# A change to a kernel

A Trainium2 kernel in raw Bass. Each change is traced through the code before it is run; then its result is given, and at the end why.

## The inputs

The reference program's inputs, by name, type and shape:

~~~text
x: float32 [2, 512, 256]
ctx_1024: float32 [2, 1024, 256]
mask_BxS2_if0: int32 [2, 1024]
g_xattn: float32 [4]
g_ffn: float32 [4]
L0_xattn_Wk: float32 [256, 256]
L0_xattn_bk: float32 [256]
L0_xattn_Wv: float32 [256, 256]
L0_xattn_bv: float32 [256]
L0_xattn_Wq: float32 [256, 256]
L0_xattn_bq: float32 [256]
L0_xattn_Woff: float32 [80, 256]
L0_xattn_boff: float32 [80]
L0_xattn_Wo: float32 [256, 256]
L0_xattn_bo: float32 [256]
L0_ffn_rhs: float32 [256, 256]
L1_xattn_Wq: float32 [16, 256, 8]
L1_xattn_Wk: float32 [16, 256, 8]
L1_xattn_Wv: float32 [16, 256, 8]
L1_xattn_Wo: float32 [128, 256]
L1_ffn_Wg: float32 [256, 8]
L1_ffn_bg: float32 [8]
L1_ffn_W1: float32 [8, 256, 1024]
L1_ffn_W2: float32 [8, 1024, 256]
L2_xattn_Wq: float32 [256, 256]
L2_xattn_bq: float32 [256]
L2_xattn_Wk: float32 [256, 256]
L2_xattn_bk: float32 [256]
L2_xattn_Wv: float32 [256, 256]
L2_xattn_bv: float32 [256]
L2_xattn_Wo: float32 [256, 256]
L2_xattn_bo: float32 [256]
L2_ffn_w1_w: float32 [1024, 256]
L2_ffn_w1_s: float32 [1024]
L2_ffn_w2_w: float32 [1024, 256]
L2_ffn_w2_s: float32 [1024]
L2_ffn_h1_w: float32 [1024, 1024]
L2_ffn_h1_s: float32 [1024]
L2_ffn_h2_w: float32 [1024, 1024]
L2_ffn_h2_s: float32 [1024]
L2_ffn_w3_w: float32 [256, 1024]
L2_ffn_w3_s: float32 [256]
L3_xattn_Wq: float32 [256, 32]
L3_xattn_bq: float32 [32]
L3_xattn_Wk: float32 [256, 32]
L3_xattn_bk: float32 [32]
L3_xattn_Wv: float32 [256, 32]
L3_xattn_bv: float32 [32]
L3_xattn_Wo: float32 [32, 256]
L3_xattn_bo: float32 [256]
L3_ffn_W_r: float32 [256, 256]
L3_ffn_W_k: float32 [256, 256]
L3_ffn_W_v: float32 [256, 256]
L3_ffn_mu_r: float32 [256]
L3_ffn_mu_k: float32 [256]
~~~

## The kernel

This version passes the check below. Parts that the changes do not touch are left out, as marked.

~~~python
from contextlib import ExitStack
import concourse.bass as bass
from concourse import mybir
F32 = mybir.dt.float32
BF16 = mybir.dt.bfloat16
F32R = mybir.dt.float32r
I32 = mybir.dt.int32
ALU = mybir.AluOpType
ACT = mybir.ActivationFunctionType
AX = mybir.AxisListType
P = 128
D = 256
DC = D // P
B = 2
S = 512
M = 1024
T = B * S
NT = T // P
QT = S // P
CT = B * M
NCT = CT // P
CH = 512
# ... lines 23 to 27 left out
WIN = 8
# ... lines 29 to 31 left out
ATT = {1: (16, 8, 256 ** -0.5), 2: (16, 16, 0.25), 3: (8, 4, 1.0 / float(32.0 ** 0.5))}
HG = 4
KT = M // P
# ... lines 35 to 48 left out
def keys_and_queries(gi):
    layer = lambda i: next(l for l in ATT if i < GROUP0[l + 1])
# ... lines 51 to 64 left out
CTX_SLOT = 4
# ... lines 66 to 70 left out
PBUFS = 4
# ... lines 72 to 75 left out
def schedule(l):
# ... lines 77 to 79 left out
    for b in range(B - 1):
        first = (b + 1) * batch * KT + CTX_SLOT + 1
# ... lines 82 to 118 left out
E_MOE, F_MOE = 8, 1024
# ... lines 120 to 124 left out
UP_PER_BANK = CH // CAP
MOE_BUFS = 3
F_GLU = 1024
NF = F_GLU // P
GC = F_GLU
UP_FS = GC // (2 * DC * P)
UP_CHUNKS = NF // UP_FS
W3_CHUNKS = NF * D // GC
GLU_HALF = list(range(UP_CHUNKS + 2 * NF))
# ... lines 134 to 140 stand in the diff
    c = GLU_ORDER[n]
    return glu_half(n) * BLOCKS + ((c + 1) * UP_FS if c < UP_CHUNKS else NF + c + 1 - UP_CHUNKS)
def glu_buffer(n):
    return sum(c < W3_FIRST for c in GLU_ORDER[:n]) % 2
def build(nc, io):
    with ExitStack() as ctx:
        def sb(name, shape, dt=F32):
            return ctx.enter_context(nc.sbuf_tensor(name, shape, dt))
        def sem(name):
            return ctx.enter_context(nc.semaphore(name))
        st_bank = [ctx.enter_context(nc.psum_tensor(f"st_bank{i}", [P, 2, CH], F32)) for i in range(2)]
        bank = [st_bank[i // 2][:, i % 2, :] for i in range(4)]
        bank += [ctx.enter_context(nc.psum_tensor(f"bank{i}", [P, CH], F32))[:, :] for i in range(4, 8)]
# ... lines 154 to 158 left out
        x = sb("x", [P, NT, D])
        xn = sb("xn", [P, NT, D])
        xnT = sb("xnT", [P, DC, T])
# ... lines 162 to 167 stand in the diff
        onesb = sb("onesb", [P, P], BF16)
        zero_row = sb("zero_row", [P, D // 2])
        before = sb("before", [P, P], BF16)
        bnst = sb("bnst", [P, NT, 6])
        mv = sb("mv", [P, NT, 2])
        rstd = sb("rstd", [P, NT])
        minus_half = sb("minus_half", [P, NT])
        tgx = sb("tgx", [P, 4])
        tgf = sb("tgf", [P, 4])
        gx = sb("gx", [P, 4])
        gf = sb("gf", [P, 4])
# ... lines 179 to 181 left out
        g_a = [[sb(f"g_a{i}{j}", [P, NF, CH], F32R) for j in range(2)] for i in range(2)]
        g_w = [[sb(f"g_w{i}{j}", [P, GC], F32R) for j in range(2)] for i in range(2)]
        g_w3 = [sb(f"g_w3{j}", [P, NF, D], F32R) for j in range(2)]
        GLU_WORDS = 4 * NF * CH + 4 * GC + 2 * NF * D
        arena_rest = sb("arena_rest", [P, ARENA - GLU_WORDS])
        class Region:
            def __init__(self, at=0):
                self.at = at
            def take(self, shape, dt=F32):
                n = 1
                for s in shape:
                    n *= s
                words = n if dt in (F32, I32) else (n + 1) // 2
                ap = arena[:, self.at:self.at + words]
                self.at += words
                assert self.at <= ARENA, self.at
                if dt != F32:
                    ap = ap.bitcast(dt)
                if len(shape) == 2:
                    ap = ap.rearrange("p (a b) -> p a b", a=shape[0])
                elif len(shape) == 3:
                    ap = ap.rearrange("p (a b c) -> p a b c", a=shape[0], b=shape[1])
                elif len(shape) == 4:
                    ap = ap.rearrange("p (a b c d) -> p a b c d", a=shape[0], b=shape[1], c=shape[2])
                return ap
        w = {}
        for l in ATT:
            e = ATT[l][0] * ATT[l][1]
            w[l] = dict(
                q=sb(f"wq{l}", [P, DC, e]), o=sb(f"wo{l}", [min(e, P), (e + P - 1) // P, D]),
                bq=sb(f"bq{l}", [min(e, P), (e + P - 1) // P]) if l > 1 else None,
                bo=sb(f"bo{l}", [1, D]) if l > 1 else None)
        vaug = {l: sb(f"vaug{l}", [P, NCT, ATT[l][0], ATT[l][1] + 1]) for l in ATT}
        wo0 = sb("wo0", [P, DC, D])
        bo0 = sb("bo0", [1, D])
        chain_dve, chain_act, chain_pool = sem("chain_dve"), sem("chain_act"), sem("chain_pool")
# ... lines 218 to 221 left out
        kv0_mm, kv0_evac, kv0_ready = sem("kv0_mm"), sem("kv0_evac"), sem("kv0_ready")
        table_written = [sem(f"table_written{i}") for i in range(4)]
# ... lines 224 to 230 stand in the diff
        gen_ld, gen_used, gen_chain = sem("gen_ld"), sem("gen_used"), sem("gen_chain")
        ctxn_ready, ctxT_mm, ctxT_ready = sem("ctxn_ready"), sem("ctxT_mm"), sem("ctxT_ready")
        out_mm, x_ready = sem("out_mm"), sem("x_ready")
# ... lines 234 to 256 left out
        unit_yT, unit_turn, over_yT, over_turn = (sem(n) for n in ("unit_yT", "unit_turn", "over_yT", "over_turn"))
        unit_st = [sem(f"unit_st{i}") for i in range(2)]
# ... lines 259 to 264 stand in the diff
        stored = sem("stored")
        var_ready, rstd_ready = sem("var_ready"), sem("rstd_ready")
# ... lines 267 to 270 left out
        a_pr = [r.take([CH]) for _ in range(PBUFS)]
        a_ph = [[r.take([CH], BF16) for _ in range(3)] for _ in range(PBUFS)]
        l0_from = r.at
        w0kv_at = r.at
        a_w0kv = r.take([DC, 2 * D])
        a_bkv = r.take([2 * D])
        w0q_at = r.at
# ... lines 278 to 282 left out
        kv0_at = r.at
# ... lines 284 to 293 left out
        a_cov, a_gpos, a_gwrap = r.take([4]), r.take([WIN]), r.take([WIN])
        ctx0 = xn
        end_l0 = r.at
# ... lines 297 to 304 left out
        assert HK * WIN <= DC * (D + HK)
        a_gW = Region(kv0_at).take([HK, WIN])
        gwin = xnT[:, :, :].rearrange("p c t -> p (c t)").rearrange("p (j e) -> p j e", j=WIN)
        a_mask = a_prod[0]
        a_iref = a_W[:, 0].rearrange("p a j -> p (a j)").bitcast(I32)
        a_ref = a_W[:, 1].rearrange("p a j -> p (a j)")
# ... lines 311 to 316 stand in the diff
        prob = [r.take([HG, S]) for _ in range(3)]
# ... lines 318 to 320 left out
        pvs = xnT[:, 1, CH:2 * CH]
        rsum = r.take([QT, HG])
        qf = [r.take([CH]) for _ in range(2)]
        qr = [r.take([CH]) for _ in range(2)]
        qph = [[r.take([CH], BF16) for _ in range(3)] for _ in range(2)]
        after_att = r.at
# ... lines 327 to 341 left out
        over_n, over_end = sums[0][:, E_MOE:], sums[3][:, E_MOE:]
# ... lines 343 to 348 stand in the diff
        assert r.at <= after_att
        r = Region(GLU_WORDS)
        assert r.at >= after_att
        g_raw = [r.take([GC]) for _ in range(GLU_RAW)]
        gsc = r.take([4, NF])
        gs3 = r.take([D])
        g_tmp = [r.take([CH]) for _ in range(2)]
        g_silu = [r.take([CH]) for _ in range(2)]
# ... lines 357 to 367 left out
        assert r.at <= kv0_at + 4 * 2 * D
        i8xq, i8xT = r.take([NT, D], BF16), r.take([DC, T], BF16)
        i8xr, i8xsc, i8sc_bc = r.take([NT]), r.take([NT]), r.take([D])
        assert r.at <= kv0_at + 4 * 2 * D + NT * D
# ... lines 372 to 377 left out
            def link(self, ins):
                self.n += 1
                ins.then_inc(self.s, 1)
                self.eng.wait_ge(self.s, self.n)
# ... lines 382 to 384 left out
        def _(sp):
            def ld(dst, src, s):
                sp.dma_start(dst, src).then_inc(s, 16)
# ... lines 388 to 439 left out
            sp.wait_ge(flag_ready, 1)
# ... lines 441 to 497 left out
            def moe_loads():
                sp.wait_ge(x_ready, 3 * NT)
# ... lines 500 to 526 left out
                sp.sem_inc(units_done, 1)
            def glu_chunk_load(n):
                sp.dma_start(g_raw[n % GLU_RAW], io["glu_w"][GLU_ORDER[n]]).then_inc(glu_raw[n % GLU_RAW], 16)
            def glu_first_loads():
                sp.wait_ge(x_ready, 4 * NT)
# ... lines 532 to 536 left out
            def glu_loads():
                for n in range(GLU_RAW, len(GLU_ORDER)):
                    sp.wait_ge(glu_split, n - GLU_RAW + 1)
                    glu_chunk_load(n)
            def mix_loads():
                sp.wait_ge(x_ready, 7 * NT)
# ... lines 543 to 546 left out
            sp.wait_ge(x_ready, 2 * NT)
# ... lines 548 to 558 left out
            for t in range(NT):
                sp.wait_ge(x_ready, 8 * NT - NT + t + 1)
# ... lines 561 to 563 left out
        def _(pool):
# ... lines 565 to 569 left out
            pool.memset(onesf[:], 1.0).then_inc(consts_ready, 1)
# ... lines 571 to 612 left out
            def shift_rows(l):
                for g in range(NGROUPS[l]):
                    gi = GROUP0[l] + g
                    if g == 0:
                        pool.wait_ge(x_ready, 2 * l * NT)
# ... lines 618 to 643 left out
        def _(act):
            ch = Chain(act, chain_act)
            def ln_evac(stage):
                for i in range(4):
                    c, h = i % 2, i // 2
                    act.wait_ge(xnT_mm, LN_AT[stage] * 4 + i + 1)
                    act.activation(xnT[:, c, h * CH:(h + 1) * CH], bank[i], ACT.Copy).then_inc(xnT_ready, 1)
            def ctx_evac(l, width):
                n, ec = min(P, width), max(1, width // P)
                for i in range(2 * ec):
                    c, h = i % ec, i // ec
                    act.wait_ge(ctxT_mm, CTX_BANKS0[l] + i + 1)
                    act.activation(xnT[0:n, c, h * CH:(h + 1) * CH], bank[i][0:n, :], ACT.Copy).then_inc(ctxT_ready, 1)
            def kv0_store(t):
                b, i = t // KT, t % KT
                act.wait_ge(kv0_ready, t + 1)
                src = a_kv0[t % 4]
                act.dma_start(kv_table[b, BACK + i * P:BACK + (i + 1) * P, :], src).then_inc(table_written[t % 4], 16)
                if i < QT:
                    n = min(P, ROWS - (BACK + M + i * P))
                    act.dma_start(kv_table[b, BACK + M + i * P:BACK + M + i * P + n, :], src[0:n]).then_inc(table_written[t % 4], 16)
                if i == KT - 1:
                    act.dma_start(kv_table[b, 0:BACK, :], src[P - BACK:P]).then_inc(table_written[t % 4], 16)
# ... lines 667 to 675 left out
            def row_weights(t):
                act.wait_ge(dist_ready, t + 1)
                act.activation(a_W[:, t], a_W[:, t], ACT.Relu, bias=onesf[:, 0:1]).then_inc(w_ready, 1)
# ... lines 679 to 681 left out
            for c in range(DC):
                for h in range(2):
                    act.wait_ge(qT0_mm, 2 * c + h + 1)
                    act.activation(a_qT0[:, c, h * CH:(h + 1) * CH], bank[QT_BANKS[2 * c + h]], ACT.Identity, bias=a_bq0T[:, c:c + 1]).then_inc(qT0_ready, 1)
# ... lines 686 to 701 left out
            def store_parts(k):
                l, n, c, q = chunk_of(k)
                act.wait_ge(prepk_lo, k + 1)
                for i in range(3):
                    act.dma_start(kparts[l][i, c * P:c * P + n, q * CH:(q + 1) * CH], a_ph[k % PBUFS][i][0:n]).then_inc(prep_st[k % PBUFS], 16)
            def prepare(k):
# ... lines 708 to 713 left out
                src, dst = bank[2 + k % 2][0:n, :], a_ph[k % PBUFS][0][0:n]
# ... lines 715 to 739 left out
            def i8_evac():
# ... lines 741 to 745 left out
                for i in range(4):
                    c, h = i % 2, i // 2
                    act.wait_ge(i8_tr, DC + i + 1)
                    act.activation(i8xT[:, c, h * CH:(h + 1) * CH], bank[i][:, 0:CH // 2].bitcast(BF16), ACT.Copy).then_inc(i8_qT, 1)
            i8_evac()
            def q_store(l, k):
# ... lines 752 to 754 left out
                for i in range(3):
                    act.dma_start(qparts[l][i, c * P:c * P + n, q * CH:(q + 1) * CH], qph[k % 2][i][0:n]).then_inc(qp_st[k % 2], 16)
            def attention(l):
# ... lines 758 to 774 left out
                for step in schedule(l):
# ... lines 776 to 795 left out
                    elif step[0] == "heads":
                        _, (b, c), place = step
                        act.wait_ge(ctxT_mm, CTX_BANKS0[l] + b * EC[l] + c + 1)
                        act.activation(xnT[0:n, c, b * CH:(b + 1) * CH], bank[TURN_BANKS[place % 3]][0:n, :], ACT.Copy).then_inc(ctxT_ready, 1)
# ... lines 800 to 805 left out
            def hidden(n, up, ready, down):
                for i in range(ups):
                    act.wait_ge(up, n * ups + i + 1)
                    if n >= 2 and i == 0:
# ... lines 810 to 817 stand in the diff
                for j in range(OVER):
# ... lines 819 to 822 left out
            act.wait_ge(glu_ld, 16 * 5)
            for a in range(2 * BLOCKS):
                layer, f = a // NF % 3, a % NF
                act.wait_ge(glu_mm, a + 1)
                if a >= 2:
                    act.wait_ge(act_split, a - 1)
                if layer == 0:
                    ins = act.activation(g_silu[a % 2], bank[f % 2], ACT.Silu, scale=gsc[:, 0, f:f + 1])
                else:
                    ins = act.activation(g_tmp[a % 2], bank[4 + f % 2], ACT.Gelu, scale=gsc[:, 1 + layer, f:f + 1])
                ins.then_inc(glu_act, 1)
# ... lines 834 to 836 left out
            for i in range(B * DC):
                h, c = i // DC, i % DC
                act.wait_ge(rk_mm, i + 1)
                act.activation(kact[:, c, h * CH:(h + 1) * CH], bank[i], ACT.Relu).then_inc(rk_act, 1)
# ... lines 841 to 844 left out
        def _(pe):
            def transposes(src, dst_sem, base, width, ready, ready0):
# ... lines 847 to 854 left out
            def project_out(stage, wmat, width, bias, l):
                n, ec = min(P, width), max(1, width // P)
                for t in range(NT):
                    if t % QT == 0:
                        pe.wait_ge(ctxT_ready, CTX_BANKS0[l] + (t // QT + 1) * ec)
                    if t >= 2:
                        pe.wait_ge(x_ready, stage * NT + t - 1)
# ... lines 862 to 866 left out
                    ins.then_inc(out_mm, 1)
            def kv0_products(first, last):
                for t in range(first, last):
# ... lines 870 to 873 left out
                    for c in range(DC):
                        ins = pe.matmul(bank[4 + t % 2], ctxT[:, c, t * P:(t + 1) * P], a_w0kv[:, c, :], start=(c == 0), stop=(c == DC - 1))
# ... lines 876 to 882 left out
            for c in range(DC):
                for h in range(2):
                    for i in range(DC):
                        ins = pe.matmul(bank[QT_BANKS[2 * c + h]], a_w0q[:, i, c * P:(c + 1) * P], xnT[:, i, h * CH:(h + 1) * CH], start=(i == 0), stop=(i == DC - 1))
# ... lines 887 to 894 left out
            for t in range(NT):
                o = q0_bank(t)
                for i in range(DC):
# ... lines 898 to 906 stand in the diff
                l, n, c, q = chunk_of(k)
                if k >= 2:
                    pe.wait_ge(prepk_rest, k - 1)
                for i in range(DC):
                    ins = pe.matmul(bank[2 + k % 2][0:n, :], a_wkv[l][:, i, c * P:c * P + n], ctxT[:, i, q * CH:(q + 1) * CH], start=(i == 0), stop=(i == DC - 1))
                ins.then_inc(prepk_mm, 1)
                for l in ATT:
# ... lines 914 to 917 left out
                    for i in range(DC):
                        ins = pe.matmul(o, ctxT[:, i, k * P:(k + 1) * P], a_wkv[l][:, i, EW[l]:2 * EW[l]], start=(i == 0), stop=(i == DC - 1 and l == 1))
                    if l > 1:
                        ins = pe.matmul(o, onesf[0:1, :], a_bv[l][0:1, 0:EW[l]], start=False, stop=True)
# ... lines 922 to 932 left out
            pe.wait_ge(x_ready, NT)
# ... lines 934 to 944 left out
            for t in range(NT):
                if t % QT == 0:
                    pe.wait_ge(i8_qT, DC + 1 + (t // QT + 1) * DC)
                if t >= 2:
                    pe.wait_ge(x_ready, NT + t - 1)
                for c in range(DC):
                    ins = pe.matmul(bank[4 + t % 2][:, 0:D], i8xT[:, c, t * P:(t + 1) * P], i8wT[:, c, :], start=(c == 0), stop=(c == DC - 1))
                ins.then_inc(out_mm, 1)
            def attention(l):
# ... lines 954 to 1026 left out
                def output(which, place):
# ... lines 1028 to 1030 left out
                    for j in range(2):
# ... lines 1032 to 1037 left out
                        ins.then_inc(out_mm, 1)
# ... lines 1039 to 1075 left out
            pe.matmul(bank[5][:, 0:NT * E_MOE], onesf[:], mskd.rearrange("p t e -> p (t e)"), start=True, stop=True).then_inc(den_mm, 1)
# ... lines 1077 to 1128 left out
            over = pe.value_load(over_i[0:1, OVER:OVER + 1], min_val=0, max_val=1)
            with pe.If(over):
                pe.wait_ge(unit_y, E_MOE)
                for j in range(OVER):
                    pe.wait_ge(over_w, 48 * (j + 1))
                    unit_transposes(j, unit_in[:, 0], over_tr, over_xT)
# ... lines 1135 to 1187 stand in the diff
            pe.wait_ge(fin_ld, 16 * 5)
            for i in range(B * DC):
# ... lines 1190 to 1192 left out
                for k in range(DC):
                    ins = pe.matmul(bank[i], mwk[:, k, c * P:(c + 1) * P], xk[:, k, h * CH:(h + 1) * CH], start=(k == 0), stop=(k == DC - 1))
# ... lines 1195 to 1210 left out
        def _(dve):
            ch = Chain(dve, chain_dve)
            def statistics(stage, t):
                dve.wait_ge(x_ready, (stage - 1) * NT + t + 1)
                return dve.bn_stats(bnst[:, t, :], x[:, t, :])
            def normalise(stage):
                if stage:
                    ch.link(statistics(stage, NT - 1))
                else:
                    dve.wait_ge(ld_x, 16)
                    for t in range(NT):
                        ins = dve.bn_stats(bnst[:, t, :], x[:, t, :])
                    ch.link(ins)
                for t in range(NT):
                    ins = dve.bn_aggr(mv[:, t, :], bnst[:, t, :])
                ins.then_inc(var_ready, 1)
                dve.wait_ge(var_ready, stage + 1)
                dve.wait_ge(rstd_ready, stage + 1)
                for t in range(NT):
                    dve.tensor_scalar(xn[:, t, :], x[:, t, :], mv[:, t, 0:1], rstd[:, t:t + 1], ALU.subtract, ALU.mult).then_inc(xn_ready, 1)
            def add_out(stage, tg, banks=4):
                for t in range(NT):
                    dve.wait_ge(out_mm, OUT_AT[stage] * NT + t + 1)
                    dve.scalar_tensor_tensor(x[:, t, :], bank[banks + t % 2][:, 0:D], tg, x[:, t, :], ALU.mult, ALU.add).then_inc(x_ready, 1)
# ... lines 1235 to 1250 left out
            tt = a_t.rearrange("p t k -> p (t k)")
# ... lines 1252 to 1260 left out
            for b, h in halves:
                ins = dve.tensor_scalar(tt[:, h], u[:, h], a_rlen[:, b:b + 1], MAGIC, ALU.mult, ALU.add)
            ch.link(ins)
            for b, h in halves:
                ins = dve.tensor_scalar(tt[:, h], tt[:, h], -MAGIC, a_msum[:, b:b + 1], ALU.add, ALU.mult)
            ch.link(ins)
            ch.link(dve.tensor_tensor(u, u, tt, ALU.subtract))
            for b, h in halves:
                ins = dve.tensor_scalar(tt[:, h], u[:, h], a_msum[:, b:b + 1], 0.0, ALU.mult, ALU.is_lt)
            ch.link(ins)
            for b, h in halves:
                ins = dve.scalar_tensor_tensor(u[:, h], tt[:, h], a_msum[:, b:b + 1], u[:, h], ALU.mult, ALU.add)
# ... lines 1273 to 1278 left out
            ch.link(dve.tensor_scalar(tt, tt, float(BACK), None, ALU.add))
            ch.link(dve.tensor_scalar(a_wrap, tt, float(M // 2), float(-M), ALU.is_ge, ALU.mult))
# ... lines 1281 to 1288 stand in the diff
                dve.scalar_tensor_tensor(W, W, -1.0, W, ALU.mult, ALU.min).then_inc(dist_ready, 1)
            def scores0(prod, S_out):
                return dve.tensor_reduce(S_out.rearrange("p h j -> p j h"), prod.rearrange("p j (h d) -> p j h d", h=H0), AX.X, ALU.add)
# ... lines 1292 to 1297 left out
            def rest(k):
# ... lines 1299 to 1302 left out
                src, dst, hi = bank[2 + k % 2][0:n, :], a_pr[k % PBUFS][0:n], a_ph[k % PBUFS][0][0:n]
                if l == 1:
                    ins = dve.tensor_tensor(dst, src, hi, ALU.subtract)
                else:
                    ins = dve.scalar_tensor_tensor(dst, src, a_bk[l][0:n, c:c + 1], hi, ALU.add, ALU.subtract)
                ins.then_inc(prepk_rest, 1)
            def kv0_rows(first, last):
                for t in range(first, last):
# ... lines 1311 to 1318 left out
            for t in range(NT):
# ... lines 1320 to 1325 left out
                ch.link(dve.tensor_reduce(a_sc[:, t, :], a_tmp, AX.X, ALU.add))
                kv0_rows(min(NCT, KT + 2 + 2 * t), min(NCT, KT + 4 + 2 * t))
                if t >= REST_LAG:
# ... lines 1329 to 1335 stand in the diff
            gen_links = [0]
            def general(loop0, use):
                with dve.If(uncovered):
                    for i in range(4):
                        dve.wait_ge(table_written[i], 16 * table_dmas(NCT - 4 + i))
                    if loop0 == 0:
                        dve.sem_inc(gen_used, 1)
                    for t in range(NT):
                        def link(ins):
                            gen_links[0] += 1
                            ins.then_inc(gen_chain, 1)
                            dve.wait_ge(gen_chain, gen_links[0])
                        link(dve.tensor_copy(a_gpos, a_pos[:, t, :]))
                        first = gen_links[0]
                        with dve.Fori(1, M // WIN) as s:
                            done = [0]
                            def step(ins):
                                done[0] += 1
                                ins.then_inc(gen_chain, 1)
                                dve.wait_ge(gen_chain, (s - 1) * GEN_LINKS + (first + done[0]))
# ... lines 1356 to 1388 left out
            def sum_rows(t):
                dve.wait_ge(prod_ready, NT + t + 1)
                dve.tensor_reduce(ctx0[:, t, :], a_prod[t % 2].rearrange("p j e -> p e j"), AX.X, ALU.add).then_inc(prodV_used, 1)
            dve.wait_ge(kv0_mm, NCT)
            def window_weights(t):
# ... lines 1394 to 1398 left out
                dve.tensor_reduce(a_A[t % 3], a_tmp.rearrange("p (h k) j -> p h j k", h=H0), AX.X, ALU.add).then_inc(attw_ready, 1)
# ... lines 1400 to 1412 left out
            dve.sem_inc(ctxn_ready, NT)
# ... lines 1414 to 1437 left out
            for t in range(NT):
                dve.wait_ge(out_mm, OUT_AT[1] * NT + t + 1)
                ch.link(dve.scalar_tensor_tensor(xn[:, t, :], bank[4 + t % 2][:, 0:D], i8xsc[:, t:t + 1], i8sc_bc, ALU.mult, ALU.mult))
                dve.scalar_tensor_tensor(x[:, t, :], xn[:, t, :], tgf[:, 0:1], x[:, t, :], ALU.mult, ALU.add).then_inc(x_ready, 1)
                if t:
                    statistics(2, t - 1)
            def attention(l):
                H, dh, _ = ATT[l]
                n = min(P, EW[l])
                def split_queries(first, last):
                    for k in range(QCH0[l] + first, QCH0[l] + last):
                        dve.wait_ge(qp_evac, k + 1)
                        hi, mid, lo = qph[k % 2]
                        ch.link(dve.tensor_tensor(qr[k % 2][0:n], qf[k % 2][0:n], hi[0:n], ALU.subtract))
                        ch.link(dve.tensor_copy(mid[0:n], qr[k % 2][0:n]))
                        dve.tensor_tensor(lo[0:n], qr[k % 2][0:n], mid[0:n], ALU.subtract).then_inc(qp_split, 1)
# ... lines 1454 to 1457 left out
                def reduce_half(uu, place):
# ... lines 1459 to 1464 left out
                    dve.tensor_reduce(mxh[gi % 2][:, col, hf:hf + 1], bank[TURN_BANKS[place % 3]], AX.X, ALU.max).then_inc(max_red, 1)
                    if uu % HALVES == HALVES - 1:
# ... lines 1467 to 1469 left out
                        dve.tensor_reduce(mxg[gi % 2], mxh[gi % 2], AX.X, ALU.max).then_inc(max_fin, 1)
# ... lines 1471 to 1485 left out
                for step in schedule(l):
# ... lines 1487 to 1494 left out
                    elif step[0] == "out":
                        _, (b, i), place = step
                        t = b * QT + 2 * i
                        dve.wait_ge(out_mm, OUT_AT[2 * l] * NT + t + 2)
                        dve.scalar_tensor_tensor(x[:, t:t + 2, :], bank[TURN_BANKS[place % 3]].rearrange("p (j d) -> p j d", j=2), tgx[:, l:l + 1],
                                                 x[:, t:t + 2, :], ALU.mult, ALU.add).then_inc(x_ready, 2)
# ... lines 1501 to 1534 left out
            for i in range(3):
                src = sums[i][:, E_MOE - 2 ** i:2 * E_MOE - 2 ** i]
# ... lines 1537 to 1554 left out
            ch.link(dve.tensor_reduce(gate_tok, gate, AX.X, ALU.add))
            dve.tensor_scalar(gate_tok, gate_tok, float(T), tgf[:, 1:2], ALU.mult, ALU.mult).then_inc(gate_ready, 1)
            for j in range(OVER):
                ins = dve.tensor_scalar(over_cmp[:, j], over_end, j + 0.5, None, ALU.is_lt)
            ch.link(ins)
            ch.link(dve.tensor_reduce(over_f[:, 0:OVER], over_cmp, AX.X, ALU.add))
            ch.link(dve.tensor_scalar(over_f[:, 0:OVER], over_f[:, 0:OVER], float(E_MOE - 1), None, ALU.min))
            ch.link(dve.tensor_scalar(over_f[:, OVER:OVER + 1], over_end[:, E_MOE - 1:E_MOE], 0.5, None, ALU.is_gt))
# ... lines 1563 to 1571 left out
                    dve.wait_ge(turn, n - 1)
                dve.tensor_copy(unit_outT[n % 2], bank[4 + n % 2][:, 0:DC * CAP].rearrange("p (c s) -> p c s", c=DC)).then_inc(yT, 1)
# ... lines 1574 to 1579 stand in the diff
                    if e - 1 >= 2:
                        dve.wait_ge(unit_st[(e - 1) % 2], 16 * ((e - 1) // 2))
                    copy_out(e - 1, unit_out[(e - 1) % 2], unit_turn, unit_y)
                if e + 1 < E_MOE:
# ... lines 1584 to 1589 stand in the diff
                for i in range(2):
                    dve.wait_ge(unit_st[i], 16 * E_MOE // 2)
                for j in range(OVER):
                    copy_in(j, over_tr, over_xT, over_up)
                    copy_returned(j, over_down, over_yT, over_turn)
# ... lines 1595 to 1600 stand in the diff
                if t:
# ... lines 1602 to 1608 stand in the diff
            def split_tokens(h):
                dve.wait_ge(xnT_ready, LN_AT[5] * 4 + 2 * (h + 1))
# ... lines 1611 to 1619 stand in the diff
                else:
                    hi, lo = (v[:] for v in g_w[glu_buffer(n)])
# ... lines 1622 to 1628 stand in the diff
                    dve.wait_ge(out_mm, OUT_AT[5] * NT + t + 1)
                    ch.link(dve.tensor_tensor(xn[:, t, :], bank[6 + t % 2][:, 0:D], gs3, ALU.mult))
# ... lines 1631 to 1657 stand in the diff
            dve.wait_ge(fin_ld, 16 * 5)
            ch.link(dve.tensor_scalar(mom, mmu, -1.0, 1.0, ALU.mult, ALU.add))
            dve.wait_ge(xnT_ready, (LN_AT[7] + 1) * 4)
            for i, dst in ((1, xk), (0, xr)):
                for b in range(B):
                    lo, hi = b * S, (b + 1) * S
                    for c in range(DC):
                        ch.link(dve.tensor_scalar(dst[:, c, lo:hi], xnT[:, c, lo:hi], mmu[:, i, c:c + 1], None, ALU.mult))
                        dve.scalar_tensor_tensor(dst[:, c, lo + 1:hi], xnT[:, c, lo:hi - 1], mom[:, i, c:c + 1], dst[:, c, lo + 1:hi],
                                                 ALU.mult, ALU.add).then_inc(mix_ready, 1)
            for i in range(B * DC):
                h, c = i // DC, i % DC
                dve.wait_ge(rk_act, i + 1)
                ka = kact[:, c, h * CH:(h + 1) * CH]
                dve.tensor_tensor(ka, ka, ka, ALU.mult).then_inc(rk_sq, 1)
            for t in range(NT):
# ... lines 1674 to 1678 left out
                dve.scalar_tensor_tensor(x[:, t, :], rv[:, t, :], tgf[:, 3:4], x[:, t, :], ALU.mult, ALU.add).then_inc(x_ready, 1)
def kernel(**inputs):
# ... lines 1681 to 1687 left out
    cols = lambda v: v.reshape(-1, min(P, v.size)).T
    up = _np.stack([a["L2_ffn_w1_w"].T, a["L2_ffn_w2_w"].T]).reshape(2, DC, P, UP_CHUNKS, UP_FS * P).transpose(3, 2, 0, 1, 4)
    hidden = [a[f"L2_ffn_h{i}_w"].T.reshape(NF, P, NF, P).transpose(2, 1, 0, 3) for i in (1, 2)]
    last = a["L2_ffn_w3_w"].T.reshape(W3_CHUNKS, NF // W3_CHUNKS, P, D).transpose(0, 2, 1, 3)
# ... lines 1692 to 1710 left out
    io, feed = {}, {}
    for name, v in arrays.items():
        feed[f"in_{name}"] = _np.ascontiguousarray(v)
        io[name] = nc.dram_tensor(f"in_{name}", feed[f"in_{name}"].shape, _mybir.dt.from_np(feed[f"in_{name}"].dtype), kind="ExternalInput").ap()
# ... lines 1715 to 1718 left out
~~~

## The check

Each version is built for the chip and then run in the instruction-level simulator with its race detector on. The run must end, and the outputs must be finite and agree with the reference within bounds. A version can fail by a data race, a semaphore race, a deadlock, NaN or inf, wrong values, a read of memory that it has not written, or a refusal by the build. The simulator fills memory that was never written with NaN and refuses most reads of bytes that still belong to an earlier tile.

## Change 1, to the kernel above

~~~diff
--- before.py
+++ after.py
@@ -134,7 +134,12 @@
 W3_FIRST = len(GLU_HALF)
 GLU_ORDER = GLU_HALF[:-NF] + [W3_FIRST + i for i in range(W3_CHUNKS)] + GLU_HALF[-NF:] + GLU_HALF
 GLU_RAW = 3
+GLU_CHUNKS = W3_FIRST + W3_CHUNKS
+SCAN_EACH = -(-GLU_CHUNKS // E_MOE)
+BF16_REST = 0xFFFF
 BLOCKS = 3 * NF
+def raw_loads(n):
+    return len(range(n % GLU_RAW, GLU_CHUNKS, GLU_RAW)) + n // GLU_RAW + 1
 def glu_half(n):
     return int(n >= len(GLU_HALF) + W3_CHUNKS)
 def glu_blocks(n):
@@ -162,6 +167,8 @@
         with nc.sbuf_tensor("ctxT", [P, DC, CT], F32) as ctxT:
             pass
         g_x = [sb(f"g_x{i}", [P, DC, T], F32R) for i in range(2)]
+        scan_buf = [ctxT[:, i // 2, i % 2 * GC:(i % 2 + 1) * GC] for i in range(GLU_RAW)]
+        scan_bits = ctxT[:, 1, GC:2 * GC].bitcast(I32)
         ident = sb("ident", [P, P])
         identb = sb("identb", [P, P], BF16)
         onesf = sb("onesf", [P, P])
@@ -224,7 +231,7 @@
         xn_ready, xnT_mm, xnT_ready = sem("xn_ready"), sem("xnT_mm"), sem("xnT_ready")
         qT0_mm, qT0_ready, q0_mm, q0_ready, off_mm = (sem(n) for n in ("qT0_mm", "qT0_ready", "q0_mm", "q0_ready", "off_mm"))
         dist_ready, w_ready = sem("dist_ready"), sem("w_ready")
-        cov_ready, cov_mm, flag_ready = sem("cov_ready"), sem("cov_mm"), sem("flag_ready")
+        sum_ready, sum_mm, flag_ready = sem("sum_ready"), sem("sum_mm"), sem("flag_ready")
         win_ld = [sem(f"win_ld{i}") for i in range(NWIN)]
         prod_ready, prodK_used, prodV_used = (sem(n) for n in ("prod_ready", "prodK_used", "prodV_used"))
         sub0_ready, exp0_ready, attw_ready = sem("sub0_ready"), sem("exp0_ready"), sem("attw_ready")
@@ -259,6 +266,7 @@
         over_w, over_tr, over_xT, over_up, over_hid, over_down, over_y, over_st = (sem(n) for n in (
             "over_w", "over_tr", "over_xT", "over_up", "over_hid", "over_down", "over_y", "over_st"))
         glu_raw = [sem(f"glu_raw{i}") for i in range(GLU_RAW)]
+        scan_done = sem("scan_done")
         glu_ld, glu_split, glu_mm, glu_act, act_split = (sem(n) for n in ("glu_ld", "glu_split", "glu_mm", "glu_act", "act_split"))
         fin_ld, mix_ready, rk_mm, rk_act, rk_sq, fv_mm, rv_ready = (sem(n) for n in (
             "fin_ld", "mix_ready", "rk_mm", "rk_act", "rk_sq", "fv_mm", "rv_ready"))
@@ -311,6 +319,7 @@
         a_ipos = a_W[:, 2].rearrange("p a j -> p (a j)")[:, 0:NT * WIN + NT].bitcast(I32)
         a_wrap = a_W[:, 3].rearrange("p a j -> p (a j)")
         flag_i = sb("flag_i", [1, 1], I32)
+        low_flags = sb("low_flags", [1, 2], I32)
         r = Region()
         Kc = [r.take([HG, M], BF16) for _ in range(3)]
         Qc = [r.take([HG, S], BF16) for _ in range(3)]
@@ -343,6 +352,7 @@
         assert E_MOE == 2 ** 3
         onehot_b = r.take([NT, E_MOE], BF16)
         limits = r.take([OVER, E_MOE])
+        low_sum = r.take([1])
         over_cmp, over_f = r.take([OVER, E_MOE]), r.take([OVER + 1])
         slot_i = r.take([NT], I32)
         over_i = r.take([OVER + 1], I32)
@@ -810,8 +820,15 @@
                         act.wait_ge(down, n - 1)
                     act.activation(hid[n % 2][:, i * UP_PER_BANK:(i + 1) * UP_PER_BANK, :],
                                    bank[i % 4][:, 0:UP_PER_BANK * CAP].rearrange("p (f s) -> p f s", s=CAP), ACT.Relu).then_inc(ready, 1)
+            def scan_loads(first, last):
+                for n in range(first, min(last, GLU_CHUNKS)):
+                    if n >= GLU_RAW:
+                        act.wait_ge(scan_done, n - GLU_RAW + 1)
+                    act.dma_start(scan_buf[n % GLU_RAW], io["glu_w"][n]).then_inc(glu_raw[n % GLU_RAW], 16)
+            scan_loads(0, GLU_RAW)
             for e in range(E_MOE):
                 hidden(e, unit_up, unit_hid, unit_down)
+                scan_loads(GLU_RAW + e * SCAN_EACH, GLU_RAW + (e + 1) * SCAN_EACH)
             act.wait_ge(over_ready, 1)
             over = act.value_load(over_i[0:1, OVER:OVER + 1], min_val=0, max_val=1)
             with act.If(over):
@@ -898,9 +915,9 @@
                     ins = pe.matmul(o, xnT[:, i, t * P:(t + 1) * P], a_w0q[:, i, :], start=(i == 0), stop=(i == DC - 1))
                 ins.then_inc(q0_mm, 1)
             kv0_products(KT, NCT)
-            pe.wait_ge(cov_ready, 1)
+            pe.wait_ge(sum_ready, 1)
             pe.wait_ge(kv0_ready, NCT)
-            pe.matmul(bank[4][0:1, 0:1], onesf[:, 0:1], a_cov[:, 0:1], start=True, stop=True).then_inc(cov_mm, 1)
+            pe.matmul(bank[4][0:1, 0:1], onesf[:, 0:1], a_cov[:, 0:1], start=True, stop=True).then_inc(sum_mm, 1)
             pe.wait_ge(ld_prep, 16 * 7)
             pe.wait_ge(q0_ready, NT)
             for k in range(KCHUNKS):
@@ -1135,53 +1152,64 @@
                     unit_up_products(j, 0, over_up, over_hid, over_xT)
                     unit_down_products(j, 0, over_hid, over_down, over_yT)
                     unit_turn_back(j, over_yT, over_turn, over_y)
+            pe.wait_ge(sum_ready, 2)
+            pe.matmul(bank[6][0:1, 0:1], onesf[:, 0:1], low_sum, start=True, stop=True).then_inc(sum_mm, 1)
+            pe.wait_ge(flag_ready, 3)
             ln_transposes(4)
             attention(2)
             ln_transposes(5)
             pe.wait_ge(xnT_ready, (LN_AT[5] + 1) * 4)
-            def split_products(out, stationary, moving, first, last):
-                for i, (a, b) in enumerate(((0, 0), (0, 1), (1, 0))):
-                    ins = pe.matmul(out, stationary[a], moving[b], start=(first and i == 0), stop=(last and i == 2))
-                return ins
-            for n, c in enumerate(GLU_ORDER):
-                if c >= W3_FIRST:
-                    continue
-                h = glu_half(n)
-                pe.wait_ge(glu_split, n + 1)
-                wbuf = g_w[glu_buffer(n)]
-                if c < UP_CHUNKS:
-                    for i in range(UP_FS):
-                        f = c * UP_FS + i
-                        a = h * BLOCKS + f
-                        if a >= 2:
-                            pe.wait_ge(act_split, a - 1)
-                        for j in range(2):
-                            for k in range(DC):
-                                at = (j * DC + k) * UP_FS * P + i * P
-                                ins = split_products(bank[2 * j + f % 2], [v[:, at:at + P] for v in wbuf], [v[:, k, h * CH:(h + 1) * CH] for v in g_x],
-                                                     k == 0, k == DC - 1)
+            def gated_unit(low_weights):
+                def split_products(out, weights, tokens, weights_stay, first, last):
+                    pairs = [(0, 0), (0, 1)] + [(1, 0)] * low_weights
+                    for i, (a, b) in enumerate(pairs):
+                        stationary, moving = (weights[a], tokens[b]) if weights_stay else (tokens[b], weights[a])
+                        ins = pe.matmul(out, stationary, moving, start=(first and i == 0), stop=(last and i == len(pairs) - 1))
+                    return ins
+                for n, c in enumerate(GLU_ORDER):
+                    if c >= W3_FIRST:
+                        continue
+                    h = glu_half(n)
+                    pe.wait_ge(glu_split, n + 1)
+                    wbuf = g_w[glu_buffer(n)]
+                    if c < UP_CHUNKS:
+                        for i in range(UP_FS):
+                            f = c * UP_FS + i
+                            a = h * BLOCKS + f
+                            if a >= 2:
+                                pe.wait_ge(act_split, a - 1)
+                            for j in range(2):
+                                for k in range(DC):
+                                    at = (j * DC + k) * UP_FS * P + i * P
+                                    ins = split_products(bank[2 * j + f % 2], [v[:, at:at + P] for v in wbuf], [v[:, k, h * CH:(h + 1) * CH] for v in g_x], True,
+                                                         k == 0, k == DC - 1)
+                            ins.then_inc(glu_mm, 1)
+                    else:
+                        layer, f = 1 + (c - UP_CHUNKS) // NF, (c - UP_CHUNKS) % NF
+                        a = h * BLOCKS + layer * NF + f
+                        src = g_a[(layer - 1) % 2]
+                        pe.wait_ge(glu_act, a - 1)
+                        for j in range(NF):
+                            if f == 0:
+                                pe.wait_ge(act_split, a - NF + j + 1)
+                            ins = split_products(bank[4 + f % 2], [v[:, j * P:(j + 1) * P] for v in wbuf], [v[:, j, :] for v in src], True, j == 0, j == NF - 1)
                         ins.then_inc(glu_mm, 1)
-                else:
-                    layer, f = 1 + (c - UP_CHUNKS) // NF, (c - UP_CHUNKS) % NF
-                    a = h * BLOCKS + layer * NF + f
-                    src = g_a[(layer - 1) % 2]
-                    pe.wait_ge(glu_act, a - 1)
-                    for j in range(NF):
-                        if f == 0:
-                            pe.wait_ge(act_split, a - NF + j + 1)
-                        ins = split_products(bank[4 + f % 2], [v[:, j * P:(j + 1) * P] for v in wbuf], [v[:, j, :] for v in src], j == 0, j == NF - 1)
-                    ins.then_inc(glu_mm, 1)
-                if c == len(GLU_HALF) - 1:
-                    if h == 0:
-                        pe.wait_ge(glu_split, GLU_ORDER.index(W3_FIRST + W3_CHUNKS - 1) + 1)
-                    pe.wait_ge(act_split, (h + 1) * BLOCKS)
-                    for q in range(QT):
-                        t = h * QT + q
-                        if t >= 2:
-                            pe.wait_ge(x_ready, 5 * NT + t - 1)
-                        for j in range(NF):
-                            ins = split_products(bank[6 + t % 2][:, 0:D], [v[:, j, q * P:(q + 1) * P] for v in g_a[0]], [v[:, j, :] for v in g_w3], j == 0, j == NF - 1)
-                        ins.then_inc(out_mm, 1)
+                    if c == len(GLU_HALF) - 1:
+                        if h == 0:
+                            pe.wait_ge(glu_split, GLU_ORDER.index(W3_FIRST + W3_CHUNKS - 1) + 1)
+                        pe.wait_ge(act_split, (h + 1) * BLOCKS)
+                        for q in range(QT):
+                            t = h * QT + q
+                            if t >= 2:
+                                pe.wait_ge(x_ready, 5 * NT + t - 1)
+                            for j in range(NF):
+                                ins = split_products(bank[6 + t % 2][:, 0:D], [v[:, j, :] for v in g_w3], [v[:, j, q * P:(q + 1) * P] for v in g_a[0]], False, j == 0, j == NF - 1)
+                            ins.then_inc(out_mm, 1)
+            low, no_low = (pe.value_load(low_flags[0:1, i:i + 1], min_val=0, max_val=1) for i in range(2))
+            with pe.If(no_low):
+                gated_unit(False)
+            with pe.If(low):
+                gated_unit(True)
             ln_transposes(6)
             attention(3)
             ln_transposes(7)
@@ -1281,8 +1309,8 @@
             ch.link(dve.tensor_tensor(tt, tt, a_wrap, ALU.add))
             ch.link(dve.tensor_scalar(a_wrap, tt, 0.0, None, ALU.is_ge))
             ch.link(dve.scalar_tensor_tensor(tt, tt, float(WIN - 1), a_wrap, ALU.is_le, ALU.mult))
-            dve.tensor_reduce(a_cov[:, 0:1], tt, AX.X, ALU.add).then_inc(cov_ready, 1)
-            dve.wait_ge(cov_ready, 1)
+            dve.tensor_reduce(a_cov[:, 0:1], tt, AX.X, ALU.add).then_inc(sum_ready, 1)
+            dve.wait_ge(sum_ready, 1)
             def row_weights(t):
                 W = a_W[:, t]
                 ch.link(dve.tensor_tensor(W, bc(a_u[:, t, :].unsqueeze(2), [P, HK, WIN]), bc(a_pos[:, t, :].unsqueeze(1), [P, HK, WIN]), ALU.subtract))
@@ -1329,7 +1357,7 @@
                     rest(t - REST_LAG)
                 if t + 2 < NT:
                     row_weights(t + 2)
-            dve.wait_ge(cov_mm, 1)
+            dve.wait_ge(sum_mm, 1)
             dve.tensor_scalar(flag_i[:], bank[4][0:1, 0:1], float(P * NT * HK) - 0.5, None, ALU.is_lt).then_inc(flag_ready, 1)
             dve.wait_ge(flag_ready, 1)
             uncovered = dve.value_load(flag_i[0:1, 0:1], min_val=0, max_val=1)
@@ -1574,6 +1602,14 @@
             def copy_out(n, out, turn, y):
                 dve.wait_ge(turn, n + 1)
                 dve.tensor_copy(out[0:SUB], bank[7][0:SUB].rearrange("p (i d) -> p i d", i=2)).then_inc(y, 1)
+            def scan(n):
+                dve.wait_ge(glu_raw[n % GLU_RAW], 16 * (n // GLU_RAW + 1))
+                chunk = scan_buf[n % GLU_RAW].bitcast(I32)
+                if n == 0:
+                    dve.tensor_copy(scan_bits, chunk).then_inc(scan_done, 1)
+                else:
+                    dve.wait_ge(scan_done, n)
+                    dve.tensor_tensor(scan_bits, scan_bits, chunk, ALU.bitwise_or).then_inc(scan_done, 1)
             copy_in(0, unit_tr, unit_xT, unit_up)
             for e in range(E_MOE + 1):
                 if e:
@@ -1584,6 +1620,8 @@
                     copy_in(e + 1, unit_tr, unit_xT, unit_up)
                 if e < E_MOE:
                     copy_returned(e, unit_down, unit_yT, unit_turn)
+                    for n in range(e * SCAN_EACH, min((e + 1) * SCAN_EACH, GLU_CHUNKS)):
+                        scan(n)
             dve.wait_ge(over_ready, 1)
             over = dve.value_load(over_i[0:1, OVER:OVER + 1], min_val=0, max_val=1)
             with dve.If(over):
@@ -1595,6 +1633,12 @@
                     if j:
                         dve.wait_ge(over_st, 16 * j)
                     copy_out(j, unit_out[0], over_turn, over_y)
+            dve.wait_ge(scan_done, GLU_CHUNKS)
+            ch.link(dve.tensor_scalar(scan_bits, scan_bits, BF16_REST, None, ALU.bitwise_and))
+            dve.tensor_reduce(low_sum, scan_bits, AX.X, ALU.max).then_inc(sum_ready, 1)
+            dve.wait_ge(sum_mm, 2)
+            dve.tensor_scalar(low_flags[:, 0:1], bank[6][0:1, 0:1], 0.5, None, ALU.is_gt).then_inc(flag_ready, 1)
+            dve.tensor_scalar(low_flags[:, 1:2], bank[6][0:1, 0:1], 0.5, None, ALU.is_lt).then_inc(flag_ready, 1)
             for t in range(NT):
                 dve.wait_ge(gathered[t // QT], 16 * QT)
                 dve.scalar_tensor_tensor(x[:, t, :], xn[:, t, :], gate_tok[:, t:t + 1], x[:, t, :], ALU.mult, ALU.add).then_inc(x_ready, 1)
@@ -1602,7 +1646,6 @@
                     statistics(4, t - 1)
             normalise(4)
             attention(2)
-            normalise(5)
             def split(src, hi, lo):
                 ch.link(dve.tensor_copy(hi, src))
                 return dve.tensor_tensor(lo, src, hi.bitcast(F32), ALU.subtract)
@@ -1611,9 +1654,9 @@
                 cols = slice(h * CH, (h + 1) * CH)
                 for c in range(DC):
                     split(xnT[:, c, cols], *(v[:, c, cols] for v in g_x))
-            def split_weights(n):
+            def split_weights(n, low_weights):
                 c = GLU_ORDER[n]
-                dve.wait_ge(glu_raw[n % GLU_RAW], 16 * (n // GLU_RAW + 1))
+                dve.wait_ge(glu_raw[n % GLU_RAW], 16 * raw_loads(n))
                 if c >= W3_FIRST:
                     rows3 = slice((c - W3_FIRST) * NF // W3_CHUNKS, (c - W3_FIRST + 1) * NF // W3_CHUNKS)
                     hi, lo = (v[:, rows3].rearrange("p f d -> p (f d)") for v in g_w3)
@@ -1622,7 +1665,10 @@
                     before = [i for i in range(n) if GLU_ORDER[i] < W3_FIRST]
                     if len(before) >= 2:
                         dve.wait_ge(glu_mm, glu_blocks(before[-2]))
-                split(g_raw[n % GLU_RAW], hi, lo).then_inc(glu_split, 1)
+                if low_weights:
+                    split(g_raw[n % GLU_RAW], hi, lo).then_inc(glu_split, 1)
+                else:
+                    dve.tensor_copy(hi, g_raw[n % GLU_RAW]).then_inc(glu_split, 1)
             def add_glu(h):
                 for q in range(QT):
                     t = h * QT + q
@@ -1631,27 +1677,39 @@
                     dve.scalar_tensor_tensor(x[:, t, :], xn[:, t, :], tgf[:, 2:3], x[:, t, :], ALU.mult, ALU.add).then_inc(x_ready, 1)
                     if t:
                         statistics(6, t - 1)
-            split_tokens(0)
-            split_weights(0)
-            split_weights(1)
-            split_tokens(1)
-            dve.wait_ge(glu_ld, 16 * 5)
-            a = 0
-            for n, c in enumerate(GLU_ORDER):
-                if c < W3_FIRST:
-                    for _ in range(UP_FS if c < UP_CHUNKS else 1):
-                        layer, f = a // NF % 3, a % NF
-                        dve.wait_ge(glu_act, a + 1)
-                        if layer == 0:
-                            if a >= 2:
-                                dve.wait_ge(act_split, a - 1)
-                            ch.link(dve.scalar_tensor_tensor(g_tmp[a % 2], bank[2 + f % 2], gsc[:, 1, f:f + 1], g_silu[a % 2], ALU.mult, ALU.mult))
-                        split(g_tmp[a % 2], *(v[:, f, :] for v in g_a[layer % 2])).then_inc(act_split, 1)
-                        a += 1
-                if n + 2 < len(GLU_ORDER):
-                    split_weights(n + 2)
-                if c == len(GLU_HALF) - 1:
-                    add_glu(glu_half(n))
+            def gated_unit(low_weights):
+                split_weights(0, low_weights)
+                split_weights(1, low_weights)
+                normalise(5)
+                split_tokens(0)
+                split_tokens(1)
+                dve.wait_ge(glu_ld, 16 * 5)
+                a = 0
+                for n, c in enumerate(GLU_ORDER):
+                    if c < W3_FIRST:
+                        for _ in range(UP_FS if c < UP_CHUNKS else 1):
+                            layer, f = a // NF % 3, a % NF
+                            dve.wait_ge(glu_act, a + 1)
+                            if layer == 0:
+                                if a >= 2:
+                                    dve.wait_ge(act_split, a - 1)
+                                ch.link(dve.scalar_tensor_tensor(g_tmp[a % 2], bank[2 + f % 2], gsc[:, 1, f:f + 1], g_silu[a % 2], ALU.mult, ALU.mult))
+                            split(g_tmp[a % 2], *(v[:, f, :] for v in g_a[layer % 2])).then_inc(act_split, 1)
+                            a += 1
+                    if n + 2 < len(GLU_ORDER):
+                        split_weights(n + 2, low_weights)
+                    if c == len(GLU_HALF) - 1:
+                        add_glu(glu_half(n))
+            links = ch.n
+            low, no_low = (dve.value_load(low_flags[0:1, i:i + 1], min_val=0, max_val=1) for i in range(2))
+            with dve.If(no_low):
+                gated_unit(False)
+                dve.sem_inc(chain_dve, len(GLU_ORDER))
+            links_without = ch.n
+            ch.n = links
+            with dve.If(low):
+                gated_unit(True)
+            assert ch.n == links_without + len(GLU_ORDER)
             normalise(6)
             attention(3)
             normalise(7)
~~~

### Trace

1. Hunks in order.
 - Constants: GLU_CHUNKS, SCAN_EACH, BF16_REST, raw_loads.
 - `scan_buf`, `scan_bits`: views of ctxT, whose bytes g_x also takes.
 - cov_ready/cov_mm renamed sum_ready/sum_mm; new semaphore scan_done.
 - New `low_flags` [1,2] I32; `low_sum` [P,1] in the MoE arena.
 - ACT: `scan_loads`, DMAs on glu_raw between the `hidden` calls.
 - PE: renamed coverage sum; a 1x1 matmul into bank[6], a wait on flag_ready 3; the gated unit under two Ifs.
 - DVE: renamed coverage sum; `scan`, AND, max, two flags; normalise(5) moved inside `gated_unit`; split_weights with or without low halves; `sem_inc(chain_dve, 42)`.

2. Constants. NF=8, UP_FS = 1024/(2·2·128) = 2, UP_CHUNKS=4, W3_CHUNKS=2, GLU_HALF has 20 entries, W3_FIRST=20. GLU_CHUNKS=22, SCAN_EACH=3. GLU_ORDER is 12+2+8+20 = 42 long and indexes 0..21, so a scan of chunks 0..21 covers all weights.

3. Bytes of the scan. ctxT is [P,2,2048] fp32, 16 KiB per partition. The three buffers are (0, 0:1024), (0, 1024:2048), (1, 0:1024); scan_bits is (1, 1024:2048). They are disjoint. Could PE still read ctxT when `scan_loads(0, GLU_RAW)` starts? The printed ctxT reads, kv0, K and V products, precede `pe.wait_ge(x_ready, NT)` on PE. ACT has passed attention(1), whose `act.wait_ge(ctxT_mm, ...)` is met by later PE matmuls. The Trainium skill says matmuls complete in program order, so those reads are done. The other tenant, g_x, is written by split_tokens, after all scans on DVE.

4. glu_raw counts. Scan loads fall 8 in slot 0 (0,3,..,21), 7 in slot 1, 7 in slot 2. raw_loads(0)=8+1=9, raw_loads(1)=8, raw_loads(41): slot 2, 7+13+1=21. Can two DMAs on one semaphore be in flight? ACT loads chunk n after `scan_done` n-2, so scan n-3 has run, and that scan waited for its full 16·k. SP's first chunk load follows `sp.wait_ge(x_ready, 4 * NT)`. Those increments come after `dve.wait_ge(scan_done, GLU_CHUNKS)`, so every scan DMA has landed first. Each wait has one set of increments that can meet it.

5. Deadlock in the MoE loop. After hidden(0) ACT loads 3,4,5, waiting scan_done 1,2,3; DVE gives these in iteration 0 after copy_returned(0), which needs hidden(0), already issued. Middle: after hidden(4) ACT loads 15..17, waiting 13..15, given by DVE iteration 4. Last: after hidden(6) chunk 21 waits 19, given at the start of iteration 6's scans; DVE iteration 7 scans 21. Could PE need hidden(e+1) before down(e)? PE's unit loop and CAP are left out. bank[7] viewed as `(i d)` with i=2 and the [DC, CAP] copy from one bank limit CAP to 256, so UP_PER_BANK is at least 2. Then F_MOE's 8 blocks fill at most four banks, which `bank[i % 4]` holds without reuse inside a unit. No printed line makes a cycle.

6. Scan arithmetic. Chunk 0 is moved by `tensor_copy` int32 to int32. The Trainium skill says integers are converted to fp32, exact only below 2^24. A pattern with 16 zero low bits has at most 15 or 16 significant bits and survives. If the copy converts so, only the lowest few bits of another pattern can round away. OR is bitwise and exact in raw-bit mode. The AND takes an integer immediate 0xFFFF, a raw pattern in that mode. Had it been taken as a float pattern, high bits would pass and the flag would favour the complete path. AND clears the sign, so max is 0..65535; the sum over 128 partitions stays below 2^24. Max is no low-precision accumulation.

7. Ordering of the scan result. Each scan waits scan_done n before reading scan_bits; the AND waits 22 and is linked before the reduce. PE waits sum_ready 2, reads low_sum and writes bank[6]; every DVE MoE copy precedes that increment, and ACT's printed MoE reads are of banks 0..3. DVE reads bank[6] after sum_mm 2; PE goes on only after flag_ready 3. No collision follows. low_sum is written before its read; its bytes could meet a later arena load, but that load's wait is left out. DVE adds to x only after sum_mm 2, so any load gated on stage-3 x_ready follows.

8. low_flags. DVE's value_load has no direct wait on flag_ready 3. Is the write complete? PE waited 3 before attention(2), and DVE's "out" steps wait out_mm from that attention, so both increments precede the load. PE waited itself. The tests `> 0.5` and `< 0.5` on an integer sum select exactly one branch on both engines.

9. g_w written before normalise(5). g_w begins at word 4·8·512 = 16384, which may lie in attention buffers such as qph. Could PE, ACT or a DMA still use them? DVE has left attention(2), whose final "out" waits for PE's last products. Those depend on the head copies by ACT, and PE finishes in order, so the Kc, Qc and prob reads are done. The qph stores feed Qc through DRAM; SP's wait there is left out, but data flow requires it. The old normalise(5) wait added nothing about these buffers. split_weights(0) and (1) need no glu_mm, so PE waiting for xn cannot block them.

10. Chain counts. Without low halves split_weights makes no link; with them `split` makes one, 42 times. All other links, normalise(5) included, are equal. `sem_inc(chain_dve, 42)` makes up the count; every earlier link was waited on at once, so no chain increment is pending. `ch.n = links` resets for the second build and the assert matches. normalise(6) then waits total+1 on either path.

11. Gated products. Without low halves the pairs are weight-high with token-high and token-low. The dropped term is zero when the low 16 bits are zero, provided the F32R copy keeps bf16 values; hi keeps them as before in the high part. For w3, weights are moving and tokens stationary, as before: `(tokens[b], weights[a])`. start is at i=0 and stop at the last of two or three pairs. The low buffers are not written and not read. g_raw is released by the copy's own increment, and PE waits glu_split n+1; buffer reuse still waits glu_blocks(before[-2]). glu_mm, act_split and out_mm totals are equal in both branches, so ACT outside the Ifs sees the same counts.

12. Weighing. No fault was found. The riskiest new access is the early g_w write over attention memory, closed by `dve.wait_ge(out_mm, OUT_AT[2 * l] * NT + t + 2)`. Next is the shared glu_raw count, closed by SP's x_ready wait. Residual doubt lies in the left-out arena loads and the integer immediate. The forecast is a pass.

Verdict before the run: it passes the check (chance of passing: 80 in 100).

### Result

The version failed with a data race.

~~~text
RaceCondition: Single-core race (core 0)
READ(g_x0) without proper synchronization with prior op WRITE(g_x0) which is DVE instruction #1069, but this READ is only synchronized with DVE instructions through #1068.
Prior Instruction I-13610 : DVE TensorCopy wait:S[xnT_ready]>=18 out=[dt.float32r@g_x0_set:[[2048, 128], [1, 512]]] in=[dt.float32@xnT_set:[[2048, 128], [1, 512]]]  update:S[chain_dve]++1
Current Instruction I-7396 :  PE Matmult wait:S[glu_split]>=1 out=[dt.float32@st_bank0_set:[[1024, 128], [1, 512]]] in=[dt.float32r@g_x0_set:[[2048, 128], [1, 512]], dt.float32r@g_w00_set:[[1024, 128], [1, 128]]] start_tensor_calc=True stop_tensor_calc=False tile_size=(128, 128) tile_position=(0, 0) 
~~~

## Trying a fix

PE's first gated matmul waits `glu_split` >= 1 and reads `g_x0`, which DVE #1069, a token `tensor_copy`, writes; PE is ordered only through #1068. The old code ran `split_tokens(0)` before `split_weights(0)`, so `glu_split` 1 also covered the first half's tokens. Now both weight calls precede `normalise(5)` and `split_tokens(0)`; that order set the fault off. `xnT_ready` shows that `xnT` is complete, not that it was split. PE needs a completion from the last low-half write of `split_tokens(0)`. Moving the weights back would undo the early preparation, so `scan_done` is continued past 22 and PE waits for 23. The second half needs no wait: its first chunk, n = 22, is split after `split_tokens(1)`. `g_w3` keeps its own `glu_split` wait.

~~~diff
--- before.py
+++ after.py
@@ -1167,4 +1167,5 @@
                         ins = pe.matmul(out, stationary, moving, start=(first and i == 0), stop=(last and i == len(pairs) - 1))
                     return ins
+                pe.wait_ge(scan_done, GLU_CHUNKS + 1)
                 for n, c in enumerate(GLU_ORDER):
                     if c >= W3_FIRST:
@@ -1654,5 +1655,6 @@
                 cols = slice(h * CH, (h + 1) * CH)
                 for c in range(DC):
-                    split(xnT[:, c, cols], *(v[:, c, cols] for v in g_x))
+                    ins = split(xnT[:, c, cols], *(v[:, c, cols] for v in g_x))
+                ins.then_inc(scan_done, 1)
             def split_weights(n, low_weights):
                 c = GLU_ORDER[n]
~~~

Increment 23 rides on the last token write of the first half, so both `g_x` buffers are ready for PE. DVE reaches it without needing a gated product, and PE has already issued the transposes it needs, so no cycle forms. Increment 24 follows the counted 23 on DVE, and earlier waits reach only 22. Either branch adds two. The remaining risk is a hidden fault later in the unit or in the chain count after the branch. Chance of passing: 85 in 100.

The patched version passed the check.

The run confirms that the patch cures the fault in the simulator; it was not run on a chip. It gives up one possible overlap: PE waits for both `c` of the first half before any product, as it did before the change. The early weight preparation is kept, and no other place needed mending for this run. `low_flags` selects one `gated_unit` per run, so this run leaves the other one unproven.

## Why change 1 failed

The rule comes from the message and the code: a wait covers only what is ordered before the increments that it counts. Before change 1 program order on DVE made `pe.wait_ge(glu_split, n + 1)` cover tokens too. Both blocks of chunk 0 (a = 0, 1) were exposed; a = 2 waits `act_split` 1, which DVE issues after both token splits.

A chip can be harmed too (not run): the Trainium skill's overview calls unsynchronised concurrent access a real hazard. PE could multiply whatever the `ctxT` bytes, which `g_x` shares, still held.

The trace in hindsight. Step 11 left the gap, though its words are true: "g_raw is released by the copy's own increment, and PE waits glu_split n+1". It checked that wait for `g_w` only and never asked who orders `g_x`, the other operand of the same matmul. Step 9 looked straight at the move ("g_w written before normalise(5)") but tested only older tenants of those bytes and a deadlock. Step 1 recorded `normalise(5)` as moved and missed that `split_weights` had overtaken `split_tokens`.

The removed lines `split_tokens(0)`, `split_weights(0)` beside the added `split_weights(0, low_weights)` … `split_tokens(0)` showed it: `(LN_AT[5] + 1) * 4` on `xnT_ready` counts ACT copies, and no other printed PE wait ahead of chunk 0's products has an increment that follows `split_tokens`.

Step 12's "No fault was found" falls with it. The recounted `raw_loads` values 9, 8 and 21, and the 42 extra links, stand.

To carry over. When a change reorders producers on one engine, list every operand of each consumer and find the increment that follows that operand's own writer, because a semaphore named for one buffer may have been covering another through program order alone.
